# Splitting the broadcast of the kept softmax inverses into two group-wise DMAs, with matching waits in the Pool engine's y scaling

A Trainium2 kernel in raw Bass, reviewed for correctness before it was run.

## The reference

~~~python
import numpy as np
import jax
import jax.numpy as jnp
def _softmax(x, axis=-1):
    return jax.nn.softmax(x, axis=axis)
def _gelu(x):
    return jax.nn.gelu(x, approximate=True)
def _silu(x):
    return jax.nn.silu(x)
def _sigmoid(x):
    return jax.nn.sigmoid(x)
def _layernorm(x, axis=-1, eps=1e-05):
    m = jnp.mean(x, axis=axis, keepdims=True)
    v = jnp.var(x, axis=axis, keepdims=True)
    return (x - m) / jnp.sqrt(v + eps)
def _scatter_add(tgt, idx, src, axis=0):
    return tgt.at[idx].add(src)
def _segment_sum(src, seg, n):
    return jax.ops.segment_sum(src, seg, n)
kernel_name = 'mk_macaron_d1_jaxref_r8_867f2d'
def setup_inputs(seed: int=0):
    np.random.seed(seed)
    _w = jnp.asarray
    def _L0_attn_setup():
        import jax, jax.numpy as jnp
        import numpy as np
        B, L, D = (2, 256, 128)
        H, HD = (16, 64)
        LD = 32
        key = jax.random.key(seed)
        ks = jax.random.split(key, 6)
        s = lambda fan_in: 1.0 / np.sqrt(fan_in)
        x_bld = jax.random.normal(ks[0], (B, L, D), dtype=jnp.float32)
        Wq = jax.random.normal(ks[1], (D, H, HD), dtype=jnp.float32) * s(D)
        Wkv_down = jax.random.normal(ks[2], (D, LD), dtype=jnp.float32) * s(D)
        Wk_up = jax.random.normal(ks[3], (LD, H, HD), dtype=jnp.float32) * s(LD)
        Wv_up = jax.random.normal(ks[4], (LD, H, HD), dtype=jnp.float32) * s(LD)
        Wout = jax.random.normal(ks[5], (H, HD, D), dtype=jnp.float32) * s(H * HD)
        return {'x_bld': x_bld, 'Wq': Wq, 'Wkv_down': Wkv_down, 'Wk_up': Wk_up, 'Wv_up': Wv_up, 'Wout': Wout}
    _L0_attn_in = _L0_attn_setup()
    def _L0_ffn_setup():
        import jax, jax.numpy as jnp
        import numpy as np
        INT4_QMAX = 7.0
        def simulate_quantize_int4(w):
            scale = jnp.max(jnp.abs(w)) / INT4_QMAX
            q = jnp.clip(jnp.round(w / scale), -8.0, 7.0)
            return q * scale
        key = jax.random.key(seed)
        k_x, k_w, k_bias, k_a, k_b = jax.random.split(key, 5)
        d_in, features, rank = (128, 128, 16)
        x = jax.random.normal(k_x, (4, 1024, d_in), dtype=jnp.float32)
        kernel = jax.random.normal(k_w, (d_in, features), dtype=jnp.float32)
        bias = jax.random.normal(k_bias, (features,), dtype=jnp.float32)
        a = jax.random.normal(k_a, (d_in, rank), dtype=jnp.float32) * (1.0 / np.sqrt(d_in))
        b = jax.random.normal(k_b, (rank, features), dtype=jnp.float32) * 0.01
        return {'x': x, 'kernel': kernel, 'bias': bias, 'a': a, 'b': b}
    _L0_ffn_in = _L0_ffn_setup()
    _d = {'L0_attn_x_bld': _L0_attn_in['x_bld'], 'L0_attn_Wq': _L0_attn_in['Wq'], 'L0_attn_Wkv_down': _L0_attn_in['Wkv_down'], 'L0_attn_Wk_up': _L0_attn_in['Wk_up'], 'L0_attn_Wv_up': _L0_attn_in['Wv_up'], 'L0_attn_Wout': _L0_attn_in['Wout'], 'L0_ffn_kernel': _L0_ffn_in['kernel'], 'L0_ffn_bias': _L0_ffn_in['bias'], 'L0_ffn_a': _L0_ffn_in['a'], 'L0_ffn_b': _L0_ffn_in['b']}
    _x0 = _d['L0_attn_x_bld']
    _d['L0_attn_x_bld'] = jax.random.normal(jax.random.fold_in(jax.random.key(seed), 1), (16, 512, 128), dtype=_x0.dtype)
    del _x0
    return _d
def reference(L0_attn_x_bld, L0_attn_Wq, L0_attn_Wkv_down, L0_attn_Wk_up, L0_attn_Wv_up, L0_attn_Wout, L0_ffn_kernel, L0_ffn_bias, L0_ffn_a, L0_ffn_b):
    def _L0_attn_ref(x_bld, Wq, Wkv_down, Wk_up, Wv_up, Wout):
        import jax, jax.numpy as jnp
        import numpy as np
        B, L, D = (2, 256, 128)
        H, HD = (16, 64)
        LD = 32
        q_blhd = jnp.einsum('bld,dhk->blhk', x_bld, Wq)
        latent_bll = jnp.einsum('bld,dc->blc', x_bld, Wkv_down)
        k_blhd = jnp.einsum('blc,chk->blhk', latent_bll, Wk_up)
        v_blhd = jnp.einsum('blc,chk->blhk', latent_bll, Wv_up)
        attn = jnp.einsum('bqhd,bkhd->bhqk', q_blhd, k_blhd) / jnp.sqrt(jnp.asarray(HD, dtype=x_bld.dtype))
        l = x_bld.shape[1]
        mask = (jnp.arange(l)[None, :] <= jnp.arange(l)[:, None])[None, None]
        neg_inf = jnp.finfo(attn.dtype).min
        attn = jax.nn.softmax(jnp.where(mask, attn, neg_inf), axis=-1)
        y_blhd = jnp.einsum('bhqk,bkhd->bqhd', attn, v_blhd)
        return jnp.einsum('bqhd,hdo->bqo', y_blhd, Wout)
    def _L0_ffn_ref(x, kernel, bias, a, b):
        import jax, jax.numpy as jnp
        import numpy as np
        INT4_QMAX = 7.0
        def simulate_quantize_int4(w):
            scale = jnp.max(jnp.abs(w)) / INT4_QMAX
            q = jnp.clip(jnp.round(w / scale), -8.0, 7.0)
            return q * scale
        w = simulate_quantize_int4(kernel)
        y = jnp.einsum('bsd,df->bsf', x, w) + bias
        lora = jnp.einsum('bsr,rf->bsf', jnp.einsum('bsd,dr->bsr', x, a), b)
        return y + lora
    x = L0_attn_x_bld
    x = x + 0.5 * _L0_ffn_ref(_layernorm(x, axis=-1), L0_ffn_kernel, L0_ffn_bias, L0_ffn_a, L0_ffn_b)
    x = x + _L0_attn_ref(_layernorm(x, axis=-1), L0_attn_Wq, L0_attn_Wkv_down, L0_attn_Wk_up, L0_attn_Wv_up, L0_attn_Wout)
    x = x + 0.5 * _L0_ffn_ref(_layernorm(x, axis=-1), L0_ffn_kernel, L0_ffn_bias, L0_ffn_a, L0_ffn_b)
    return x
_drawn_inputs = setup_inputs
def setup_inputs(seed=0):
    import zlib
    import numpy as np
    out = dict(_drawn_inputs(seed))
    spreads = {}
    factors = {'L0_ffn_a': 8.0, 'L0_ffn_b': 8.0}
    for name, (base, spread) in spreads.items():
        noise = np.random.default_rng([zlib.crc32(name.encode()), seed]).standard_normal(out[name].shape)
        drawn = base * np.exp(spread * noise) if base else spread * noise
        out[name] = jnp.asarray(drawn.astype(out[name].dtype))
    for name, factor in factors.items():
        out[name] = (out[name] * factor).astype(out[name].dtype)
    return out
~~~

## The kernel before

This version passed the check below.

Parts that the change does not touch are left out, as marked.

~~~python
from contextlib import ExitStack
import concourse.bass as bass
from concourse import mybir
F32 = mybir.dt.float32
F32R = mybir.dt.float32r
ALU = mybir.AluOpType
ACT = mybir.ActivationFunctionType
AX = mybir.AxisListType
P = 128
B, L, D = 16, 512, 128
H, HD, LD = 16, 64, 32
RANK = 16
TT = L // P
HG = P // LD
G = H // HG
EPS = 1e-5
QMAX = 7.0
ROUND = 1.5 * 2.0 ** 23
KS = 3 * LD
TRIO = 3
HALF_TILE = P // 2
SUB = L // HALF_TILE
MASK_ROWS = -(-HALF_TILE // TRIO)
STEP_BITS = 52
CLEAR_BITS = 20
KC = KS + MASK_ROWS
KM = KC + 1
REGION = 8
STRIPS = REGION * (TT - 1) + 2 * TT + 2
HIDDEN = [(REGION + 2) * j + 3 for j in range(TT)]
SEEN = [slice(REGION * j + 2 * (1 - half), (REGION + 2) * j + 3 - half) for j in range(TT) for half in range(2)]
OWN = [slice((REGION + 2) * j + 2, (REGION + 2) * j + 4) if half == 0 else slice(REGION * j, REGION * j + 2)
       for j in range(TT) for half in range(2)]
LATER = [slice(REGION * (TT - 1) + 2 * j + 2, REGION * (TT - 1) + 2 * j + 4) for j in range(TT - 1)]
PLACES = [(0, REGION, 0, 2, 2, TT), (2, REGION + 2, 0, 2, 1, TT), (REGION + 2, REGION, 0, 0, 2, TT - 1),
          (2 * REGION + 4, REGION, 2, 0, 2, TT - 2), (3 * REGION + 6, REGION, 4, 0, 2, TT - 3)]
MASK_CHAIN = TRIO + 2 + 2 + TRIO + 1 + 2 + 1
MASK_STEPS = MASK_CHAIN + 2 * 4
F_UNITS = 8
HALF = H // 2
LATS = 3
RING = 3
PAIRS = HALF // 2
MAX_ROWS = PAIRS * SUB
HALF_UNITS = ([unit for p in (0, 2) for unit in (
    [(p, 7)], [(p, 6), (p, 0)], [(p, 5), (p, 1)], [(p, 4), (p, 2)],
    [(p + 1, 7)], [(p + 1, 6), (p + 1, 0)], [(p + 1, 5), (p + 1, 1)], [(p + 1, 4), (p + 1, 2)], [(p, 3), (p + 1, 3)])])
PAIR_UNITS = len(HALF_UNITS) // 2
A_UNITS = 2 * len(HALF_UNITS) + 2
def max_order(delay):
    return ([(0, u) for u in HALF_UNITS] + [(1, u) for u in HALF_UNITS[:delay]] + [(0, None)]
            + [(1, u) for u in HALF_UNITS[delay:]] + [(1, None)])
MAX_ORDER, FIRST_MAX_ORDER = max_order(4), max_order(1)
def order_of(b):
    return FIRST_MAX_ORDER if b == 0 else MAX_ORDER
def turn_of(b, half):
    return order_of(b).index((half, None))
def last_of(b, half):
    return max(v for v, (of, unit) in enumerate(order_of(b)) if of == half and unit)
KEYS_UNIT, QUERY_UNIT = 3, 4
T_UNITS = 3
EARLY_MASKS = 2
STEPS = G * TT
PARTS_OF = [[None, (0, 1), (1, 1), (2, 1), (3, 1)], [None, (0, 2), (2, 2)], [None, (0, 4)], [None]]
BANKS = [(g, j, part) for g in range(G) for j, parts in enumerate(PARTS_OF) for part in parts]
SCORES = len(BANKS)
GROUP_SCORES = SCORES // G
DMA = 16
Q_DMAS = 3 * HG // 2
def wait_batch(eng, sem, t, off, per, k):
    if t * per + off * per + k > 0:
        eng.wait_ge(sem, t * per + off * per + k)
def nth(par):
    return DMA // 2, DMA - DMA // 2 * par
def scores_by(s):
    return max(u for u, (g, j, part) in enumerate(BANKS) if g * TT + j == s) + 1
MAX_AT = [
    8, 8, 8, 11, 11, 11, 13, 14, 15, 15, 17, 19, 19, 20, 21, 23, 23, 25, 25, 29, 29, 31, 33, 33, 33, 35, 36, 37,
    37, 39, 40, 41, 41, 42, 44, 45, 45, 48]
FIRST_MAX_AT = [
    6, 6, 6, 6, 6, 6, 9, 9, 10, 11, 11, 11, 14, 15, 17, 21, 21, 21, 24, 24, 25, 28, 31, 31, 31, 32, 32, 35, 35,
    39, 40, 40, 40, 43, 45, 45, 47, 51]
FRONT_AT = [2, 4, 11, 15, 19, 30, 31, 37]
PROJECT_AT = [23, 25, 27, 28]
TAIL_AT = [35, 43]
WEIGH_AT = [[9, 9, 13, 13], [17, 21, 21, 21], [31, 31, 33, 33], [47, 47, 50, 50]]
ONES_AT = [21, 39, 50, 50]
LAST_WEIGH_AT = [[8, 12, 15, 15], [20, 21, 21, 21], [32, 39, 39, 39], [50, 61, 62, 65]]
LAST_ONES_AT = [39, 45, 60, 81]
assert all(a <= b for at in (MAX_AT, FIRST_MAX_AT) for a, b in zip(at, [*at[1:], MAX_AT[0] + SCORES]))
MASK_AT = [32, 33, 36, 38]
FRONT_ACT_AT = [3, 0, 13, 16, 20, 30, 32, 39]
NORM_AT = [9, 9, 9, 9]
TAIL_ACT_AT = 36
READ_AT = [15, 28, 37, 49]
SUM_AT = 6
STATS_AT = 6
LOW_AT = [14, 16, 21, 30, 32, 40]
TAIL_SUM_AT = 28
TAIL_STATS_AT = 31
OUT_AT = 43
NEXT_STATS_AT = 23
TURN_AT = 16
INVERT_AT = 7
SCALE_AT = [10, 10, 14, 17]
ADD_AT = [[8, 10, 11], [19, 21, 21], [22, 34, 37], [39, 45, 49]]
FIRST_RSTD_AT = 38
RSTD_AT = 6
TAIL_RSTD_AT = 35
BIAS_AT = 1
TAIL_BIAS_AT = 34
OPENING_FRONT_AT = [1, 3, 9, 14, 20, 22, 30, 37]
OPENING_FRONT_ACT_AT = [10, 43, 20, 24, 28, 29, 35, 38]
OPENING_NORM_AT = [11, 11, 11, 18]
OPENING_SUM_AT = 2
OPENING_STATS_AT = 5
OPENING_LOW_AT = [15, 29, 32, 35, 40, 41]
OPENING_TURN_AT = 25
VALUES_AT = 37
OPENING_NEXT_STATS_AT = 17
OPENING_FIRST_RSTD_AT = 36
OPENING_RSTD_AT = 14
OPENING_BIAS_AT = 7
LAST_ADD_AT = [[5, 23, 24], [27, 33, 33], [36, 41, 42], [42, 48, 85]]
AWAKE = 2
WARM = [6, 1, 2, 1]
BUSY = [1, 6, 0, 1]
WIDE_FROM = GROUP_SCORES
GROUP_ADDS = TT - 1
POOL_GROUPS = 2
# ... lines 131 to 140 left out
def macaron_block(nc, x, wq, wkv_down, wk_up, wv_up, wout, ffn_w, ffn_bias, ffn_a, ffn_b, out):
    ctx = ExitStack()
    with ctx:
        def sb(name, shape, dt=F32):
            return ctx.enter_context(nc.sbuf_tensor(name, shape, dt))
        def sem(name):
            return ctx.enter_context(nc.semaphore(name))
        x_tiles = x.rearrange("b (i p) d -> b p i d", p=P)
        out_tiles = out.rearrange("b (i p) d -> b p i d", p=P)
        y_sb = sb("y_sb", [P, G, L])
        y_norm = sb("y_norm", [P, G, L])
        wq_in = y_norm[:, 0:2].rearrange("p g l -> p (g l)")
        wout_in = y_norm[:, 2:4].rearrange("p g (e o) -> p (g e) o", o=D)
        wk_in = y_sb[0:LD, 0:2].rearrange("p g l -> p (g l)")
        wv_in = y_sb[0:LD, 2:4].rearrange("p g l -> p (g l)")
        wkv4 = sb("wkv4", [P, HG, LD])
        a_in = sb("a_in", [P, RANK])
        half_bias = sb("half_bias", [P, D])
# ... lines 159 to 198 left out
        max_t = [sb(f"max_t{i}", [MAX_ROWS, P], F32R) for i in range(2)]
        first_probs = [sb(f"first_probs{i}", [P, HG, L]) for i in range(2)]
        later_probs = [[sb(f"later_probs{j}_{i}", [P, HG, L - P * j]) for j in range(1, TT)] for i in range(2)]
        totals = [sb(f"totals{i}", [P, HG, L - P]) for i in range(2)]
        ffn_in, b_in = totals[1][:, 0, 0:D], totals[1][0:RANK, 1, 0:D]
        early = later_probs[1][0][:].rearrange("p e q -> p (e q)")
# ... lines 205 to 210 left out
        banks = [ctx.enter_context(nc.psum_tensor(f"bank{i}", [P, L], F32)) for i in range(8)]
# ... lines 212 to 265 left out
        den_done = sem("den_done")
        y_free = sem("y_free")
        den_free = sem("den_free")
        den_made = sem("den_made")
        den_kept = sem("den_kept")
        den_spread = sem("den_spread")
        y_normed = sem("y_normed")
        y_closed = sem("y_closed")
        out_full = sem("out_full")
        x2_closed = sem("x2_closed")
        t_dve = sem("t_dve")
        t_moments = sem("t_moments")
        t_pool = sem("t_pool")
        t_rstd_made = sem("t_rstd_made")
        x2b_made = sem("x2b_made")
        x2b_begun = sem("x2b_begun")
        half_out = sem("half_out")
        t_full = sem("t_full")
        t_free = sem("t_free")
        out_stored = sem("out_stored")
        waits_passed = sem("waits_passed")
        def wait_batch_alone(eng, sem, t, off, per, k):
            wait_batch(eng, sem, t, off, per, k)
            eng.sem_inc(waits_passed, 1)
        def probs_of(g, j):
            return later_probs[g % 2][j - 1] if j else first_probs[g % 2]
        def max_bank(t, v):
            return ring[(t * A_UNITS + v) % RING]
        def stages(t):
            return [0 <= t + off < B for off in (0, 1, 2, -1)]
        def is_first(t):
            return t == -2
        def low_by_pool(t):
            return t == -1
        def front_bank(t, u):
            own = (score0, score1, y_bank, den_bank)
            return own[u - QUERY_UNIT] if is_first(t) and QUERY_UNIT <= u < QUERY_UNIT + G else aux
        def rounds(eng, one_round):
            for t in range(-2, B + 1):
                one_round(t, t % 2)
        def strips(par, rows, of):
            return keys[par][0:rows, of, :].rearrange("r s k -> r (s k)")
        def every(strip_tile, first, step, at_once, count):
            at = strip_tile[:, first:first + at_once, :]
            return bass.AP(at.tensor, at.offset, [at.ap[0], [step * HALF_TILE, count], [1, at_once * HALF_TILE]])
        def stack_head(eng, par, half, e, parts=range(3)):
            for part in parts:
                src = (q_high, q_high, q_low)[part]
                dst = q_stack[par][part * LD:(part + 1) * LD, half * PAIRS + e].rearrange("c w o q -> c (w o q)")
                eng.dma_start(dst.bitcast(F32), src[e * LD:(e + 1) * LD, half].rearrange("c w o q -> c (w o q)").bitcast(F32)
                              ).then_inc(q_stacked[half][e // 2], DMA)
        def place_keys(eng, par):
            staged = keys_staged[:].rearrange("c (b k) -> c b k", k=HALF_TILE).bitcast(F32)
            for to, step, of, of_step, at_once, count in PLACES:
                eng.dma_start(every(keys[par][0:KS].bitcast(F32), to, step, at_once, count),
                              every(staged, of, of_step, at_once, count)).then_inc(keys_landed, DMA)
        def kept_inverse(b):
            return out_tiles[b][:, 0, :]
        def spread_inverse(eng, b):
            rows = kept_inverse(b)[0:G * TT]
            spread = bass.AP(rows.tensor, rows.offset, [[LD * D, HG], [0, LD], [1, G * L]])
            eng.dma_start(y_norm[:].rearrange("c g q -> c (g q)"), spread).then_inc(den_spread, DMA)
        block = ctx.enter_context(nc.Block())
        @block.sync
        def _(sp):
            sp.dma_start(ffn_in, ffn_w).then_inc(ffn_loaded, DMA)
            sp.dma_start(x_in[:, 0], x_tiles[0]).then_inc(x_loaded[0], DMA)
            bias = ffn_bias.rearrange("(o f) -> o f", o=1).broadcast_to([P, D])
            sp.dma_start(half_bias[:], bias).then_inc(bias_loaded, DMA)
            sp.dma_start(wkv4[:], wkv_down[:, None, :].broadcast_to([P, HG, LD])).then_inc(wkv_loaded, DMA)
            for dst, src in (
                (wv_in[:], wv_up.rearrange("c h k -> c (h k)")),
                (wout_in[:], wout.rearrange("(g e) k o -> (e k) g o", e=2)),
            ):
                sp.dma_start(dst, src).then_inc(late_loaded, DMA)
            def one_round(t, par):
                attend, top, prep, end = stages(t)
                def place_max(half):
                    wait_batch_alone(sp, a_free, t, 1 - half, A_UNITS, turn_of(t + 1 - half, half) + 1)
                    dst = q_stack[(1 + half + par) % 2][KC:KM, half * PAIRS:(half + 1) * PAIRS]
                    sp.dma_start(dst.rearrange("o p w e q -> o (p w) (e q)").bitcast(F32),
                                 max_t[half][:].bitcast(F32)).then_inc(max_landed[half], DMA)
                if attend:
                    place_max(1)
                if end:
                    wait_batch_alone(sp, x1_saved[1 - par], t, -1, *nth(1 - par))
                    wait_batch_alone(sp, t_free, t, -2, T_UNITS, 1)
                    sp.dma_start(x1_back[:], out_tiles[t - 1]).then_inc(x1_loaded, DMA)
                if t + 3 < B:
                    wait_batch_alone(sp, f_free, t, 1, F_UNITS, 2)
                    sp.dma_start(x_in[:, 1 - par], x_tiles[t + 3]).then_inc(x_loaded[1 - par], DMA)
                if prep:
                    wait_batch_alone(sp, f_free, t, 2, F_UNITS, 2)
                    sp.dma_start(out_tiles[t + 2], x1[:, par]).then_inc(x1_saved[par], DMA)
                if attend and end:
                    wait_batch_alone(sp, den_free, t, -1, 1, 1)
                    wait_batch_alone(sp, x1_loaded, t, -1, DMA, DMA)
                    sp.dma_start(kept_inverse(t - 1), den_inv[:]).then_inc(den_kept, DMA)
                    wait_batch_alone(sp, den_kept, t, -1, DMA, DMA)
                    spread_inverse(sp, t - 1)
                def stack_queries(half):
                    wait_batch_alone(sp, f_free, t, 2, F_UNITS, QUERY_UNIT + 2 * (half + 1))
                    wait_batch_alone(sp, s_full, t, 0, SCORES, SCORES // 2 * (half + 1))
                    if low_by_pool(t):
                        sp.wait_ge(low_made, 2 + G // 2 * (half + 1))
                    for e in range(HG):
                        early = is_first(t) and half == 0 and e < PAIRS // 2
                        stack_head(sp, par, half, e, range(2, 3) if early else range(3))
                if top and t < 0:
                    place_max(0)
                if is_first(t):
                    sp.wait_ge(f_free, KEYS_UNIT + 1)
                    place_keys(sp, par)
                if t == 0:
                    place_max(0)
                if prep:
                    stack_queries(0)
                if attend and top and t > 0:
                    place_max(0)
                if end:
                    first = 0
                    if not attend:
                        first = TT // 2
                        sp.wait_ge(half_out, 1)
                        sp.dma_start(out_tiles[t - 1][:, 0:first], x2b[:, 0:first]).then_inc(out_stored, DMA)
                    wait_batch_alone(sp, t_free, t, -1, T_UNITS, 3)
                    sp.dma_start(out_tiles[t - 1][:, first:], x2b[:, first:]).then_inc(out_stored, DMA)
                if prep:
                    if not is_first(t):
                        wait_batch_alone(sp, f_free, t, 2, F_UNITS, KEYS_UNIT + 1)
                        wait_batch_alone(sp, s_full, t, 0, SCORES, SCORES)
                        if low_by_pool(t):
                            sp.wait_ge(low_made, 2)
                        place_keys(sp, par)
                    stack_queries(1)
            rounds(sp, one_round)
            sp.wait_ge(out_stored, DMA * (B + 1))
            sp.wait_ge(den_kept, DMA * (B - 1))
            for saved in x1_saved:
                sp.wait_ge(saved, DMA * B // 2)
        @block.gpsimd
        def _(pool):
            nc.gpsimd.memset(identity[:], 0.0).then_inc(const_made, 1)
            nc.gpsimd.memset(ones[:], 1.0).then_inc(const_made, 1)
            nc.gpsimd.memset(neg_half[:], -0.5).then_inc(const_made, 1)
            nc.gpsimd.memset(row_ones[:], 0.0).then_inc(const_made, 1)
            pool.wait_ge(const_made, 4)
            nc.gpsimd.affine_select(out=identity[:], in_=identity[:], compare_op=ALU.not_equal, fill=1.0, base=0,
                                    pattern=[[-1, P]], channel_multiplier=1).then_inc(const_made, 1)
            pool.wait_ge(const_made, 5)
            nc.gpsimd.tensor_scalar(centering[:], identity[:], -1.0 / D, None, ALU.add).then_inc(const_made, 1)
            pool.wait_ge(const_made, 6)
            for a in range(TRIO):
                nc.gpsimd.memset(mask_q[:, a::TRIO], 2.0 ** (STEP_BITS * (1 - a))).then_inc(mask_made, 1)
            pool.wait_ge(mask_made, TRIO)
            nc.gpsimd.affine_select(out=mask_q, in_=mask_q, compare_op=ALU.is_ge, fill=0.0, base=0,
                                    pattern=[[1, HALF_TILE]], channel_multiplier=-TRIO).then_inc(mask_made, 1)
            pool.wait_ge(mask_made, TRIO + 1)
# ... lines 424 to 444 left out
                pool.wait_ge(mask_made, base + 5 + TRIO)
                nc.gpsimd.affine_select(out=mask_k, in_=mask_k, compare_op=ALU.is_ge, fill=0.0, base=0,
                                        pattern=[[1, HALF_TILE]], channel_multiplier=-TRIO).then_inc(mask_made, 1)
                pool.wait_ge(mask_made, MASK_CHAIN)
                for i in range(2):
                    nc.gpsimd.memset(every(keys[i][0:KS], HIDDEN[0], REGION + 2, 1, TT).bitcast(F32), 0.0).then_inc(mask_made, 1)
                    nc.gpsimd.memset(every(keys[i][KS:KC], HIDDEN[0], REGION + 2, 1, TT).bitcast(F32),
                                     -2.0 ** (STEP_BITS + CLEAR_BITS)).then_inc(mask_made, 1)
                    for first, step in ((1, REGION), (2, REGION + 2)):
                        nc.gpsimd.tensor_copy(every(keys[i][KS:KC], first, step, 1, TT),
                                              mask_k[:, None, :].broadcast_to([MASK_ROWS, TT, HALF_TILE])
                                              ).then_inc(mask_made, 1)
                pool.wait_ge(mask_made, MASK_STEPS)
            def select_rows():
                nc.gpsimd.memset(row_ones[:, G * TT - 1::G * TT], 1.0).then_inc(ones_made, 1)
                pool.wait_ge(ones_made, 1)
            def one_round(t, par):
                attend, top, prep, end = stages(t)
                first_rstd_at = OPENING_FIRST_RSTD_AT if t < 0 else FIRST_RSTD_AT
                rstd_at = OPENING_RSTD_AT if t < 0 else RSTD_AT
                bias_at = OPENING_BIAS_AT if t < 0 else BIAS_AT
                def inverse_deviation(mv, var, rstd, chain, links, done):
                    nc.gpsimd.tensor_scalar(var, mv[:, :, 1], EPS, None, ALU.add).then_inc(chain, 1)
                    pool.wait_ge(chain, links)
                    nc.gpsimd.tensor_tensor(rstd, var, neg_half[:], ALU.pow).then_inc(done, 1)
                def first_rstd(off):
                    wait_batch_alone(pool, f_moments, t, off, 2, 1)
                    wait_batch(pool, f_free, t, off - 1, F_UNITS, 2)
                    inverse_deviation(f_mv[:, 0], f_var[:, 0], f_rstd[:, 0], f_pool, (t + off) * 4 + 1, f_rstd_made)
                def second_rstd():
                    wait_batch_alone(pool, f_moments, t, 2, 2, 2)
                    wait_batch(pool, f_normed, t, 1, TT, TT)
                    nc.gpsimd.tensor_scalar(f_var[:, 1], f_mv[:, 1, :, 1], EPS, None, ALU.add).then_inc(f_pool, 1)
                    nc.gpsimd.tensor_scalar(f_shift[:, 0], f_mv[:, 1, :, 0], -1.0, None, ALU.mult).then_inc(f_pool, 1)
                    wait_batch(pool, f_pool, t, 2, 4, 3)
                    nc.gpsimd.tensor_tensor(f_rstd[:, 1], f_var[:, 1], neg_half[:], ALU.pow).then_inc(f_pool, 1)
                    wait_batch(pool, f_pool, t, 2, 4, 4)
                    nc.gpsimd.tensor_tensor(f_shift[:, 1], f_shift[:, 0], f_rstd[:, 1], ALU.mult).then_inc(f_rstd_made, 1)
                def tail_rstd():
                    wait_batch_alone(pool, t_moments, t, -1, 1, 1)
                    wait_batch(pool, t_free, t, -2, T_UNITS, 3)
                    inverse_deviation(t_mv[:], t_var[:], t_rstd[:], t_pool, t, t_rstd_made)
                def close_y(i):
                    tile = slice(i * P, (i + 1) * P)
                    wait_batch(pool, y_free, t, -1, G, G)
                    pool.wait_ge(den_made, i + 1)
                    nc.gpsimd.tensor_tensor(y_norm[:, :, tile], y_sb[:, :, tile], y_norm[:, :, tile],
                                            ALU.mult).then_inc(y_normed, 1)
                def add_probs(off, g, j):
                    wait_batch(pool, exp_done, t, off, SCORES, scores_by(g * TT + j))
                    if j == 1:
                        wait_batch(pool, den_done, t, off, G, g - 1)
                    else:
                        wait_batch(pool, added, t, off, G * GROUP_ADDS, g * GROUP_ADDS + j - 1)
                    total = totals[g % 2][:, :, (j - 1) * P:]
                    nc.gpsimd.tensor_tensor(total, first_probs[g % 2][:, :, P:] if j == 1 else total, probs_of(g, j)[:],
                                            ALU.add).then_inc(added, 1)
                def scale_y(g):
                    if g == 0:
                        wait_batch(pool, den_spread, t, -1, DMA, DMA)
                        wait_batch(pool, y_free, t, -1, G, G)
                    nc.gpsimd.tensor_tensor(y_norm[:, g, :], y_sb[:, g, :], y_norm[:, g, :], ALU.mult).then_inc(y_normed, 1)
                def take_low(n):
                    pool.wait_ge(f_free, F_UNITS + n + 3)
                    if n > 0:
                        pool.wait_ge(low_made, n)
                    if n == 0:
                        pool.wait_ge(xh_made, 2)
                        nc.gpsimd.tensor_tensor(x_low[:], x_copy, x_high[:].bitcast(F32), ALU.subtract).then_inc(low_made, 1)
                    elif n == 1:
                        pool.wait_ge(kh_made, 2)
                        low = keys_staged[LD:2 * LD, :]
                        nc.gpsimd.tensor_tensor(low, keys_copy, low.bitcast(F32), ALU.subtract).then_inc(low_made, 1)
                    else:
                        g = n - 2
                        pool.wait_ge(qh_made, G + g + 1)
                        nc.gpsimd.tensor_tensor(q_low[:, g // 2, :, g % 2, :], y_sb[:, g].rearrange("p (w q) -> p w q", q=HALF_TILE),
                                                q_high[:, g // 2, :, g % 2, :].bitcast(F32), ALU.subtract).then_inc(low_made, 1)
                def halve_bias():
                    pool.wait_ge(bias_loaded, DMA)
                    nc.gpsimd.tensor_scalar(half_bias[:], half_bias[:], 0.5, None, ALU.mult).then_inc(const_made, 1)
                    pool.wait_ge(const_made, 7)
                def add_bias():
                    wait_batch(pool, f_full, t, 2, F_UNITS, 1)
                    nc.gpsimd.tensor_tensor(x_in[:, par], x_in[:, par], half_bias[:, None, :].broadcast_to([P, TT, D]),
                                            ALU.add).then_inc(xb_made, 1)
                def tail_bias():
                    first = 0
                    if not attend:
                        first = TT - 1
                        pool.wait_ge(x2_closed, first)
                        wait_batch(pool, out_stored, t, -1, DMA, 0)
                        nc.gpsimd.tensor_tensor(x2b[:, 0:first], x2[:, 0:first],
                                                half_bias[:, None, :].broadcast_to([P, first, D]), ALU.add).then_inc(x2b_begun, 1)
                        pool.wait_ge(x2b_begun, 1)
                    wait_batch(pool, t_free, t, -1, T_UNITS, 1)
                    wait_batch(pool, out_stored, t, -1, DMA, 0)
                    nc.gpsimd.tensor_tensor(x2b[:, first:], x2[:, first:], half_bias[:, None, :].broadcast_to([P, TT - first, D]),
                                            ALU.add).then_inc(x2b_made, 1)
                for u in range(SCORES):
                    for n, at in enumerate(OPENING_LOW_AT):
                        if low_by_pool(t) and u == at:
                            take_low(n)
                    if is_first(t) and u == 0:
                        first_rstd(2)
                    if t + 3 < B and u == first_rstd_at:
                        first_rstd(3)
                    for g in range(G):
                        if attend and end and u == SCALE_AT[g]:
                            scale_y(g)
                    if end and not attend and u == SCALE_AT[0]:
                        close_y(0)
                        close_y(2)
                    for off, there in ((-1, end), (0, attend)):
                        for g in range(G):
                            for j in range(1, TT):
                                if there and (t + off < B - 1 or g < POOL_GROUPS) and u - SCORES * off == add_at(t + off, g, j):
                                    add_probs(off, g, j)
# ... lines 563 to 578 left out
        def _(act):
# ... lines 580 to 586 left out
            def mask_queries(i, g):
                heads = q_stack[i][KS:KC, 2 * g:2 * (g + 1)].rearrange("r p w e q -> r (p w e) q")
                nc.scalar.activation(heads, mask_q[:, None, :].broadcast_to([MASK_ROWS, HG * SUB, HALF_TILE]),
                                     ACT.Copy).then_inc(mask_kept, 1)
            def keep_transposed(half):
                act.wait_ge(w_pe, 4 + half)
                js = slice(half * HG, (half + 1) * HG)
                q_bank, k_bank = (ring[0], ring[2]) if half == 0 else (ring[1], score0)
                nc.scalar.activation(wq_t[:, js, :].rearrange("p j d -> p (j d)"), q_bank[:], ACT.Copy)
                nc.scalar.activation(wk_t[:, js, :].rearrange("p j c -> p (j c)"), k_bank[:, 0:HG * LD],
                                     ACT.Copy).then_inc(w_act, 1)
            act.wait_ge(mask_made, TRIO + 2)
            for g in range(EARLY_MASKS):
                mask_queries(0, g)
            def one_round(t, par):
# ... lines 602 to 604 left out
                def exp(u):
                    g, j, part = BANKS[u]
                    wait_batch(act, s_full, t, 0, SCORES, u + 1)
                    if part is None:
                        wait_batch(act, pv_done, t, 0, STEPS, (g - 2) * TT + j + 1)
                        wait_batch(act, added, t, 0, G * GROUP_ADDS, (g - 2) * GROUP_ADDS + max(j, 1))
                        out, heads, cols = probs_of(g, j)[:, :, 0:P], HG, P
                    else:
                        (e, heads), cols = part, L - P * (j + 1)
# ... lines 614 to 681 left out
        def _(pe):
# ... lines 683 to 701 left out
            def transpose_weights(half):
                pe.wait_ge(w_loaded, 2 * DMA)
                q_bank, k_bank = (ring[0], ring[2]) if half == 0 else (ring[1], score0)
                for n in range(HG):
                    j = half * HG + n
                    nc.tensor.transpose(q_bank[:, n * P:(n + 1) * P], wq_in[:, j * P:(j + 1) * P], identity[:])
                    last = nc.tensor.transpose(k_bank[:, n * LD:(n + 1) * LD], wk_in[:, j * P:(j + 1) * P], identity[0:LD, 0:LD])
                last.then_inc(w_pe, 1)
            def query_products(half):
                pe.wait_ge(w_act, half + 1)
                for n in range(HG):
                    for odd in range(2):
                        rows = slice(odd * HD, (odd + 1) * HD)
                        last = nc.tensor.matmul(product_banks[half][odd][:, n * LD:(n + 1) * LD], wq_t[rows, half * HG + n, :],
                                                wk_t[rows, half * HG + n, :], start=True, stop=True)
                last.then_inc(w_pe, 1)
            def transpose_values():
# ... lines 719 to 723 left out
            def value_products():
                pe.wait_ge(w_dve, 8)
                for j in range(H // 2):
                    for odd, o_bank in enumerate(ring[0:2]):
                        rows = slice(odd * HD, (odd + 1) * HD)
                        e, g = (2 * j + odd) % HG, (2 * j + odd) // HG
                        last = nc.tensor.matmul(o_bank[e * LD:(e + 1) * LD, g * D:(g + 1) * D], wv_t[rows, j, :],
                                                wout_in[rows, j, :], start=True, stop=True)
                last.then_inc(w_pe, 1)
            def one_round(t, par):
                attend, top, prep, end = stages(t)
                front_at = OPENING_FRONT_AT if t < 0 else FRONT_AT
                def score(u):
# ... lines 737 to 749 left out
                    if part is None:
                        for half in range(2):
                            w = 2 * j + half
                            out = bank[:].rearrange("p (e q) -> p e q", e=HG)[:, :, half * HALF_TILE:(half + 1) * HALF_TILE]
                            last = nc.tensor.matmul(out, strips(par, KM, OWN[w]), q_stack[par][:, pair:pair + HG, w, of, :],
                                                    start=True, stop=True)
                    else:
# ... lines 757 to 761 left out
                def row_sums(off, g, i, of, start, stop):
                    row = G * TT - 1 - g * TT - i
                    for e in range(HG):
                        last = nc.tensor.matmul(den_bank[e * LD:(e + 1) * LD, 0:P], row_ones[:, row:row + LD],
                                                of[:, e, :], start=start, stop=stop)
# ... lines 767 to 772 left out
                def weigh_latents(off, g, j):
# ... lines 774 to 782 left out
                    if direct_sums(t + off, g):
                        last = last_sums(g, j)
                        if j == TT - 1:
                            last.then_inc(den_done, 1)
                    for e in range(HG):
                        last = nc.tensor.matmul(y_bank[e * LD:(e + 1) * LD, j * P:L], lat[(t + off) % LATS][:, j, :],
                                                probs_of(g, j)[:, e, 0:L - P * j], start=(j == 0), stop=(j == TT - 1))
# ... lines 790 to 880 left out
                def stay_busy_by_columns(n):
                    pe.wait_ge(exp_done, B * SCORES)
                    for i in range(n):
                        for e in range(HG):
                            nc.tensor.matmul(score1[e * LD:(e + 1) * LD, 0:L], identity[:, e * LD:(e + 1) * LD],
                                             w_out[:], start=True, stop=True)
                def project_out(i):
# ... lines 888 to 897 left out
                    for g in range(G):
                        last = nc.tensor.matmul(out_tile(t, i), y_norm[:, g, i * P:(i + 1) * P],
                                                w_out[:, g, :], start=(g == 0), stop=(g == G - 1))
                    if i == TT - 1:
# ... lines 902 to 955 left out
        def _(dve):
# ... lines 957 to 984 left out
            def keep_queries(half):
                dve.wait_ge(w_pe, 6 + half)
                js = slice(half * HG, (half + 1) * HG)
                of = [bank[:, 0:HG * LD].rearrange("p (j c) -> p j c", c=LD) for bank in product_banks[half]]
                for odd in range(2):
                    last = nc.vector.tensor_scalar(query_high[:, js, odd, :], of[odd], HD ** -0.5, None, ALU.mult)
# ... lines 991 to 995 left out
            def keep_values():
# ... lines 997 to 999 left out
                for odd, o_bank in enumerate(ring[0:2]):
                    for e in (odd, odd + 2):
                        rows = slice(e * LD, (e + 1) * LD)
                        last = nc.vector.tensor_copy(w_out[rows].rearrange("p g o -> p (g o)"), o_bank[rows, :])
                last.then_inc(w_dve, 1)
            def split_keys():
# ... lines 1006 to 1009 left out
            def one_round(t, par):
# ... lines 1011 to 1065 left out
                def closing():
                    invert()
                    wait_batch_alone(dve, den_free, t, -1, 1, 1)
                    for i in range(TT):
                        tile = slice(i * P, (i + 1) * P)
                        for g in range(G):
                            last = nc.vector.stream_shuffle(y_norm[:, g, tile], den_inv[:], [g * TT + i] * LD)
                        last.then_inc(den_made, 1)
                        if i % 2:
                            dve.wait_ge(den_made, i + 1)
                            wait_batch(dve, y_free, t, -1, G, G)
                            nc.vector.tensor_tensor(y_norm[:, :, tile], y_sb[:, :, tile], y_norm[:, :, tile],
                                                    ALU.mult).then_inc(y_closed, 1)
                    wait_batch(dve, x1_loaded, t, -1, DMA, DMA)
# ... lines 1080 to 1136 left out
                def turn_latents():
# ... lines 1138 to 1140 left out
                    wait_batch(dve, pv_done, t, -1, STEPS, STEPS)
                    for e in range(HG):
                        turned = front_bank(t, KEYS_UNIT)[e * LD:(e + 1) * LD].rearrange("c (i f q) -> c i f q", f=HG, q=LD)
                        last = nc.vector.transpose(lat[(t + 2) % LATS][e * LD:(e + 1) * LD], turned[:, :, e, :])
                    last.then_inc(lat_turned, 1)
# ... lines 1146 to 1190 left out
_INS = ['L0_attn_x_bld', 'L0_attn_Wq', 'L0_attn_Wkv_down', 'L0_attn_Wk_up', 'L0_attn_Wv_up', 'L0_attn_Wout',
        'L0_ffn_kernel', 'L0_ffn_bias', 'L0_ffn_a', 'L0_ffn_b']
_OUTS = [((16, 512, 128), 'float32')]
def kernel(**inputs):
# ... lines 1195 to 1200 left out
    for name in _INS:
        a = _np.ascontiguousarray(inputs[name])
        arrays[f"in_{name}_dram"] = a
        args.append(nc.dram_tensor(f"in_{name}_dram", a.shape, _mybir.dt.from_np(a.dtype), kind="ExternalInput").ap())
    for i, (shape, dtype) in enumerate(_OUTS):
        dt = _mybir.dt.from_np(_np.dtype(dtype))
        args.append(nc.dram_tensor(f"out_{i}_dram", shape, dt, kind="ExternalOutput").ap())
# ... lines 1208 to 1212 left out
~~~

## The change

The inverse denominators of a batch are parked in DRAM and spread back over `y_norm` by one broadcast DMA, and the Pool engine cannot scale any group until all of it has landed. The change cuts that DMA into pieces of `SPREAD_GROUPS = 2` head groups, both queued back to back by the sync engine. `scale_y` then waits only for the piece that holds its group, so groups 0 and 1 can be scaled while groups 2 and 3 are still arriving.

~~~diff
--- before.py
+++ after.py
@@ -66,8 +66,9 @@
 SCORES = len(BANKS)
 GROUP_SCORES = SCORES // G
 DMA = 16
 Q_DMAS = 3 * HG // 2
+SPREAD_GROUPS = 2
 def wait_batch(eng, sem, t, off, per, k):
     if t * per + off * per + k > 0:
         eng.wait_ge(sem, t * per + off * per + k)
 def nth(par):
@@ -320,12 +321,12 @@
                 eng.dma_start(every(keys[par][0:KS].bitcast(F32), to, step, at_once, count),
                               every(staged, of, of_step, at_once, count)).then_inc(keys_landed, DMA)
         def kept_inverse(b):
             return out_tiles[b][:, 0, :]
-        def spread_inverse(eng, b):
-            rows = kept_inverse(b)[0:G * TT]
-            spread = bass.AP(rows.tensor, rows.offset, [[LD * D, HG], [0, LD], [1, G * L]])
-            eng.dma_start(y_norm[:].rearrange("c g q -> c (g q)"), spread).then_inc(den_spread, DMA)
+        def spread_inverse(eng, b, g, groups):
+            rows = kept_inverse(b)[g * TT:(g + groups) * TT]
+            spread = bass.AP(rows.tensor, rows.offset, [[LD * D, HG], [0, LD], [1, groups * L]])
+            eng.dma_start(y_norm[:, g:g + groups].rearrange("c g q -> c (g q)"), spread).then_inc(den_spread, DMA)
         block = ctx.enter_context(nc.Block())
         @block.sync
         def _(sp):
             sp.dma_start(ffn_in, ffn_w).then_inc(ffn_loaded, DMA)
@@ -361,9 +362,10 @@
                     wait_batch_alone(sp, den_free, t, -1, 1, 1)
                     wait_batch_alone(sp, x1_loaded, t, -1, DMA, DMA)
                     sp.dma_start(kept_inverse(t - 1), den_inv[:]).then_inc(den_kept, DMA)
                     wait_batch_alone(sp, den_kept, t, -1, DMA, DMA)
-                    spread_inverse(sp, t - 1)
+                    for g in range(0, G, SPREAD_GROUPS):
+                        spread_inverse(sp, t - 1, g, SPREAD_GROUPS)
                 def stack_queries(half):
                     wait_batch_alone(sp, f_free, t, 2, F_UNITS, QUERY_UNIT + 2 * (half + 1))
                     wait_batch_alone(sp, s_full, t, 0, SCORES, SCORES // 2 * (half + 1))
                     if low_by_pool(t):
@@ -499,10 +501,11 @@
                     total = totals[g % 2][:, :, (j - 1) * P:]
                     nc.gpsimd.tensor_tensor(total, first_probs[g % 2][:, :, P:] if j == 1 else total, probs_of(g, j)[:],
                                             ALU.add).then_inc(added, 1)
                 def scale_y(g):
+                    if g % SPREAD_GROUPS == 0:
+                        wait_batch(pool, den_spread, t, -1, G // SPREAD_GROUPS * DMA, (g // SPREAD_GROUPS + 1) * DMA)
                     if g == 0:
-                        wait_batch(pool, den_spread, t, -1, DMA, DMA)
                         wait_batch(pool, y_free, t, -1, G, G)
                     nc.gpsimd.tensor_tensor(y_norm[:, g, :], y_sb[:, g, :], y_norm[:, g, :], ALU.mult).then_inc(y_normed, 1)
                 def take_low(n):
                     pool.wait_ge(f_free, F_UNITS + n + 3)
~~~

## The check

The check is the build for the chip, then a run in the instruction-level simulator with its race detector on. The run must end, and the outputs must be finite and agree with the reference within bounds. The ways it can end:

A. it passes
B. a data race: two accesses to the same memory (SBUF, PSUM or DRAM) that nothing orders, a PSUM bank conflict among them
C. a semaphore race: a wait that different increments can meet, or an increment or clear that is not ordered with a wait and can change what the wait sees
D. deadlock or hang: instructions wait on each other for ever, whether the build finds the cycle, the simulator stops, or the run times out
E. NaN or inf turns up in an output or on the way
F. wrong values: finite, but they differ from the reference by more than the check allows
G. a read of memory that was never written or still holds another tile's data, or an access out of bounds
H. the build refuses the kernel: no space, an operand or instruction that the hardware rules do not allow, or a check of the builder such as low-precision accumulation
I. the chip stops the program with an error

## The review, before the run

**Addresses and shapes.** `kept_inverse(b)` gives rows of D = 128 floats, and inverse row e·32 + g·4 + i belongs to head e of group g. Slicing `[g * TT:(g + groups) * TT]` moves the offset by g·4·128 = g·512 floats. The run is `groups * L` = 1024 floats, which is 8 rows. The head step `LD * D` is unchanged, so the two pieces read rows 0–7 and 8–15 of each head's block of 32. The destination `y_norm[:, g:g + groups]` is 128 × 1024 and contiguous per partition. Both sides hold 131072 elements. Safe.

**Counts.** The spread runs when `attend and end`, so t = 1..15. Each round adds 2·16 = 32. The Pool waits for 32(t−1)+16 at g = 0 and 32(t−1)+32 at g = 2. At t = 1 that is 16 and 32, and at t = 2 it is 48 and 64. The totals agree, so no wait is unreachable. The sync engine issues both pieces with no wait between them, so there is no new cycle.

**DRAM reuse.** The kept rows lie in `out_tiles[t - 1]`, which the final store overwrites. That store waits for `t_free`, which should follow `y_normed`. Group 2's scaling needs the full 32, so both reads are finished by then. The store of `den_inv` is complete before either read because of `wait_batch_alone(sp, den_kept, t, -1, DMA, DMA)`. Safe.

**`y_norm` reuse.** The waits before the spread are the same as before. The two pieces write disjoint columns. Groups 1 and 3 rely on the Pool's earlier wait at g = 0 or g = 2, which is the right grouping if that wait means what it says. Numerics are untouched.

**`den_spread`, the place that deserves the least trust.** Both DMAs are issued back to back:

`for g in range(0, G, SPREAD_GROUPS): spread_inverse(sp, t - 1, g, SPREAD_GROUPS)`

Both end in `.then_inc(den_spread, DMA)`. The wait for 32(t−1)+16 is meant to identify the first piece, but either DMA's increments can fill it. The Trainium skill's "DMA: Bandwidth & Descriptors" says that an increment of 16 is made of separate per-engine completions, that DMAs on one queue are not ordered in completion, and that two in flight on one semaphore can satisfy a wait meant for the first. It asks for one semaphore per in-flight slot.

The numbers are worse than a near miss. If the source pattern is carried as written, its slowest dimension is `HG` = 4 against 128 partitions at the destination, so by that page's rule each DMA runs on 4 engines. The sequencer then posts the other 12 at once. Two issues give 24, which passes the wait for 16 with no data landed. `scale_y(0)` could then multiply `y_sb` by stale `y_norm`, and the arriving DMA could overwrite the product.

The old wait was sound: one DMA per round, and the wait covered all outstanding increments. The wait at g = 2 remains sound for the same reason. Elsewhere the kernel keeps DMAs that can overlap on separate semaphores: `x1_saved[par]` and `x_loaded[par]` by parity, `max_landed[half]`, `q_stacked[half][e // 2]`. Groups such as the five DMAs on `keys_landed` appear to be awaited as a whole. The new g = 0 wait is an intermediate count over two unordered DMAs.

A detector that checks which increments can meet a wait should object at t = 1, the first round with a spread. It could instead report the underlying overlap on `y_norm`, Pool read or write against DMA write. It would pass only if it treats DMAs of one queue as completing in order; the parity split of `x1_saved`, which the shown code issues only from the sync queue, suggests that it does not.

A fix is a semaphore per piece, each waited at 16·t.

Chances: A 0.14, B 0.11, C 0.70, D 0.01, E 0.01, F 0.01, G 0.01, H 0.01, I 0.00.

Forecast: C.

## The result

The version failed with a semaphore race.

~~~text
SemaphoreRace: Pool (I-1340) waits for semaphore $150 den_spread >= 16, which can be met by SP (I-218) (incremented it to 16) and also by SP (I-219) (incremented it to 32): on hardware the wait may pass after either.
~~~

## The repair

A later version passed the same check. Against the failing version:

~~~diff
--- before.py
+++ after.py
@@ -263,19 +263,19 @@
         s_full = sem("s_full")
         exp_done = sem("exp_done")
         pv_done = sem("pv_done")
         added = sem("added")
         den_done = sem("den_done")
         y_free = sem("y_free")
         den_free = sem("den_free")
         den_made = sem("den_made")
         den_kept = sem("den_kept")
-        den_spread = sem("den_spread")
+        den_spread = [sem(f"den_spread{part}") for part in range(G // SPREAD_GROUPS)]
         y_normed = sem("y_normed")
         y_closed = sem("y_closed")
         out_full = sem("out_full")
         x2_closed = sem("x2_closed")
         t_dve = sem("t_dve")
         t_moments = sem("t_moments")
         t_pool = sem("t_pool")
         t_rstd_made = sem("t_rstd_made")
         x2b_made = sem("x2b_made")
@@ -319,19 +319,20 @@
             staged = keys_staged[:].rearrange("c (b k) -> c b k", k=HALF_TILE).bitcast(F32)
             for to, step, of, of_step, at_once, count in PLACES:
                 eng.dma_start(every(keys[par][0:KS].bitcast(F32), to, step, at_once, count),
                               every(staged, of, of_step, at_once, count)).then_inc(keys_landed, DMA)
         def kept_inverse(b):
             return out_tiles[b][:, 0, :]
         def spread_inverse(eng, b, g, groups):
             rows = kept_inverse(b)[g * TT:(g + groups) * TT]
             spread = bass.AP(rows.tensor, rows.offset, [[LD * D, HG], [0, LD], [1, groups * L]])
-            eng.dma_start(y_norm[:, g:g + groups].rearrange("c g q -> c (g q)"), spread).then_inc(den_spread, DMA)
+            eng.dma_start(y_norm[:, g:g + groups].rearrange("c g q -> c (g q)"), spread
+                          ).then_inc(den_spread[g // SPREAD_GROUPS], DMA)
         block = ctx.enter_context(nc.Block())
         @block.sync
         def _(sp):
             sp.dma_start(ffn_in, ffn_w).then_inc(ffn_loaded, DMA)
             sp.dma_start(x_in[:, 0], x_tiles[0]).then_inc(x_loaded[0], DMA)
             bias = ffn_bias.rearrange("(o f) -> o f", o=1).broadcast_to([P, D])
             sp.dma_start(half_bias[:], bias).then_inc(bias_loaded, DMA)
             sp.dma_start(wkv4[:], wkv_down[:, None, :].broadcast_to([P, HG, LD])).then_inc(wkv_loaded, DMA)
             for dst, src in (
@@ -497,19 +498,19 @@
                     if j == 1:
                         wait_batch(pool, den_done, t, off, G, g - 1)
                     else:
                         wait_batch(pool, added, t, off, G * GROUP_ADDS, g * GROUP_ADDS + j - 1)
                     total = totals[g % 2][:, :, (j - 1) * P:]
                     nc.gpsimd.tensor_tensor(total, first_probs[g % 2][:, :, P:] if j == 1 else total, probs_of(g, j)[:],
                                             ALU.add).then_inc(added, 1)
                 def scale_y(g):
                     if g % SPREAD_GROUPS == 0:
-                        wait_batch(pool, den_spread, t, -1, G // SPREAD_GROUPS * DMA, (g // SPREAD_GROUPS + 1) * DMA)
+                        wait_batch(pool, den_spread[g // SPREAD_GROUPS], t, -1, DMA, DMA)
                     if g == 0:
                         wait_batch(pool, y_free, t, -1, G, G)
                     nc.gpsimd.tensor_tensor(y_norm[:, g, :], y_sb[:, g, :], y_norm[:, g, :], ALU.mult).then_inc(y_normed, 1)
                 def take_low(n):
                     pool.wait_ge(f_free, F_UNITS + n + 3)
                     if n > 0:
                         pool.wait_ge(low_made, n)
                     if n == 0:
                         pool.wait_ge(xh_made, 2)
~~~

## Why

**The fault.** The change turns one DMA per round into two, and both count on the same semaphore:

`for g in range(0, G, SPREAD_GROUPS):`
`    spread_inverse(sp, t - 1, g, SPREAD_GROUPS)`

Each ends in `.then_inc(den_spread, DMA)`, and the sync engine issues the second without waiting for the first. The Pool engine then treats half of the round's count as a sign of the first piece:

`wait_batch(pool, den_spread, t, -1, G // SPREAD_GROUPS * DMA, (g // SPREAD_GROUPS + 1) * DMA)`

**The arithmetic.** The spread runs where `attend and end`, so first at t = 1. There the wait at g = 0 is for 1·32 − 1·32 + 16 = 16, and the wait at g = 2 is for 32. Only t = 1 with g = 0 gives 16, so I-1340 is the wait in that `scale_y(0)`. Only `spread_inverse` increments `den_spread`, and t = 1 issues two of them. I-218 and I-219, which the tool shows raising the count to 16 and to 32, are therefore the pieces for groups 0–1 and 2–3.

**Why that is a race.** The number 16 does not say which piece has landed. If the second piece's increments arrive first, the wait can pass while columns `y_norm[:, 0:2]` still hold old data. The instruction behind the wait reads and rewrites `y_norm[:, 0]`. The wait for 32 needs every increment outstanding, so only one set can meet it. The version before had just that kind of wait: one DMA a round, and a wait for its full 16. By the same arithmetic the g = 0 wait is ambiguous in all 15 rounds from t = 1 to t = 15. The message names only the first, and the rest is not run.

**The repair.** Three edits work together. There is now one semaphore per piece:

`den_spread = [sem(f"den_spread{part}") for part in range(G // SPREAD_GROUPS)]`

Each DMA increments its own, `den_spread[g // SPREAD_GROUPS]`. The Pool waits with `wait_batch(pool, den_spread[g // SPREAD_GROUPS], t, -1, DMA, DMA)`, which is 16·t. Each semaphore gains 16 a round, so the wait asks for all that its semaphore has been given up to that round, and the other piece can no longer contribute.

This is a cure, not a silencing. The wait now depends on the very DMA whose columns are read next. The split is kept, with `SPREAD_GROUPS`, the loop and the sliced source and destination unchanged. The sliced addresses are no part of the fault, and nor is the `y_free` wait at g = 0. The later version passed the same check, which also bears out the addresses and sizes of the split.

**What is not settled.** The failing run stopped on the semaphore rule, so nothing shows whether its numbers would have come out wrong. What keeps the next round's spread from being in flight at an older wait rests partly on lines left out. The passing run is the evidence that it holds.

## On a chip

It can do harm on a chip: by the Trainium skill's "DMA: Bandwidth & Descriptors", a DMA's 16 is the sum of separate per-engine completions, DMAs of one queue need not complete in order, and two in flight on one semaphore can satisfy a wait meant for the first. `scale_y(0)` could then multiply by stale `y_norm`, or have its product overwritten by the late DMA, with no error raised. How often is not shown, since the Pool's place in its schedule (`SCALE_AT`) may give the data time to land; no chip run is shown.

## The review in hindsight

The review was right in cause and letter. The step that decided it was to ask of the g = 0 wait which DMA could supply its count: "either DMA's increments can fill it". It also gave the number (16) that the tool reported and the round (t = 1) that this number implies, and it explained why the old wait and the g = 2 wait were sound.

Its main doubt was whether the checker lets DMAs of one queue count as completing in order. It read the parity split of `x1_saved`, issued in the shown code only from the sync queue, as a sign that it does not, and the message bears this out: both DMAs come from SP.

Two supporting steps remain unproved. The count of 24 on the chip depends on the source pattern being carried with `HG` = 4 as its slowest dimension, which the review stated as a condition. The claim that the final store follows the second spread piece leans on `t_free`, whose increments are left out. Neither carried the forecast. The fix it named, a semaphore per piece waited at 16·t, is the one the later version uses.

## What to carry to other kernels

When one DMA is split into several so that a consumer can start early, check each new wait at an intermediate count. If two DMAs in flight add to one semaphore, a part of the total does not say which one has landed, even when one engine issued both. Give each piece its own semaphore, or wait for the whole sum before touching any piece, and check in either case that no later DMA's increment of that semaphore is unordered with the wait and can change what the wait sees.
